# A change to a kernel

A Trainium2 kernel in raw Bass. Each change is traced through the code before it is run; then its result is given, and at the end why.

## The inputs

The reference program's inputs, by name, type and shape:

~~~text
L0_attn_hidden_states: float32 [4, 256, 512]
L0_attn_Wq: float32 [4096, 512]
L0_attn_bq: float32 [4096]
L0_attn_Wk: float32 [1024, 512]
L0_attn_bk: float32 [1024]
L0_attn_Wv: float32 [1024, 512]
L0_attn_bv: float32 [1024]
L0_attn_Wo: float32 [512, 4096]
L0_attn_M: float32 [8, 128, 128]
L0_attn_z: float32 [8, 128]
L0_ffn_W_base: float32 [512, 512]
L0_ffn_b_base: float32 [512]
L0_ffn_W_router: float32 [8, 512]
L0_ffn_A: float32 [8, 16, 512]
L0_ffn_B: float32 [8, 512, 16]
L1_attn_in_proj_w: float32 [18560, 512]
L1_attn_conv_w: float32 [10240, 1, 4]
L1_attn_conv_b: float32 [10240]
L1_attn_dt_bias: float32 [128]
L1_attn_A_log: float32 [128]
L1_attn_D: float32 [128]
L1_attn_norm_w: float32 [8192]
L1_attn_out_proj_w: float32 [512, 8192]
L1_ffn_W_up: float32 [512, 512]
L1_ffn_gate_w: float32 [4, 512]
L1_ffn_expert_bias: float32 [4]
L1_ffn_lora_A: float32 [4, 8, 512]
L1_ffn_lora_B: float32 [4, 512, 8]
~~~

## The kernel

This version passes the check below. Parts that the changes do not touch are left out, as marked.

~~~python
import concourse.bass as bass
import numpy as np
from concourse import mybir
from contextlib import ExitStack
F32 = mybir.dt.float32
F32R = mybir.dt.float32r
ALU = mybir.AluOpType
ACT = mybir.ActivationFunctionType
AX = mybir.AxisListType
P = 128
TOKENS, DIM = 1024, 512
NT = TOKENS // P
KT = DIM // P
HALF = 512
SEQS, CHUNKS = 4, 2
LN_EPS = 1e-5
AH, AG = 8, 4
DEN_EPS = 1e-6
SH, SP_, SG = 128, 64, 8
GH = SH // SG
UH = GH // 2
CT = UH * SP_ // P
INTER = SH * SP_
CONV_TILES = 2 + 2 * CT
PROJ_TILES = 2 + 4 * CT
TAPS = 4
PAR = CONV_TILES * (TAPS + 1) + 2 * 2 * CT
SSM_EPS = 1e-5
AW = 256
UNITS = SG * 2
UNIT = 2 * NT * UH + SEQS * UH
STEPS = 2 * NT
ORDER = [14, 10, 11, 15, 12, 13, 16, 17, 6, 0, 1, 7, 2, 3, 4, 5, 8, 9]
LEAD = 8
W_BUFS, WO_BUFS, ROW_BUFS = 3, CT, 4
def f(ap):
    return ap.bitcast(F32)
# ... lines 38 to 47 stand in the diff
        def sb(name, shape, dt=F32):
            return ctx.enter_context(nc.sbuf_tensor(name, shape, dt))
        x_saved = nc.dram_tensor("x_saved", (P, NT, DIM), F32, kind="Internal").ap()
        ncs_dram = nc.dram_tensor("ncs_rows", (NT, SH, P), F32, kind="Internal").ap()
        ecs_dram = nc.dram_tensor("ecs_rows", (SH, SEQS * P), F32, kind="Internal").ap()
        units_dram = nc.dram_tensor("units", (UNITS, P, UNIT), F32, kind="Internal").ap()
        bank = ctx.enter_context(nc.psum_tensor("bank", [P, 8, HALF], F32))
        ident = sb("ident", [P, P])
        xh = sb("xh", [P, KT, TOKENS], F32R)
        xl = sb("xl", [P, KT, TOKENS], F32R)
        w_bufs = sb("w_raw", [P, W_BUFS, KT, P]), sb("w_h", [P, 2, KT, P], F32R), sb("w_l", [P, 2, KT, P], F32R)
        x = sb("x", [P, NT, DIM])
        xdt = sb("xdt", [P, 2, UH * SP_])
        ssm_norm = Norm(nc, ctx, sems, "pn", x, ident, bank, xn=xdt)
# ... lines 62 to 81 stand in the diff
        def sb(name, shape, dt=F32):
            return ctx.enter_context(nc.sbuf_tensor(f"{tag}_{name}", shape, dt))
        def sem(name):
            return taken(nc, sems, (f"{tag}_{name}"))
        self.xn = sb("xn", [P, 2, DIM]) if xn is None else xn
        self.stats = sb("stats", [P, NT, 6])
        self.mv = sb("mv", [P, NT, 2])
        self.small = sb("small", [P, 6, NT])
        self.var_ready = sem("var_ready")
        self.sd_ready = sem("sd_ready")
        self.xn_ready = sem("xn_ready")
# ... lines 93 to 95 left out
        self.chain = sem("norm_chain")
    def statistics(self, nc, t):
        return nc.vector.bn_stats(self.stats[:, t, :], self.x[:, t, :])
def rsqrt_vector(nc, dve, link, small, sd_ready, waits=1):
    dve.wait_ge(sd_ready, waits)
    link(nc.vector.reciprocal(small[:, 2, :], small[:, 1, :]))
    link(nc.vector.tensor_tensor(small[:, 3, :], small[:, 2, :], small[:, 2, :], ALU.mult))
    link(nc.vector.tensor_tensor(small[:, 4, :], small[:, 3, :], small[:, 0, :], ALU.mult))
    link(nc.vector.tensor_scalar(small[:, 3, :], small[:, 4, :], -0.5, 1.5, ALU.mult, ALU.add))
    link(nc.vector.tensor_tensor(small[:, 5, :], small[:, 2, :], small[:, 3, :], ALU.mult))
def norm_vector(nc, dve, n, xh, xl, loaded=None):
    count = [0]
    def link(ins):
        count[0] += 1
        ins.then_inc(n.chain, 1)
        dve.wait_ge(n.chain, count[0])
# ... lines 112 to 117 left out
        last = nc.vector.bn_aggr(n.mv[:, t, :], n.stats[:, t, :])
# ... lines 119 to 121 left out
    link(nc.vector.scalar_tensor_tensor(out=n.small[:, 4, :], in0=n.mv[:, :, 0], scalar=-1.0,
                                        in1=n.small[:, 5, :], op0=ALU.mult, op1=ALU.mult))
    def normalise(t):
        if t >= 2:
            dve.wait_ge(n.turned, t - 1)
        nc.vector.tensor_scalar(n.xn[:, t % 2, :], n.x[:, t, :], n.small[:, 5, t:t + 1], n.small[:, 4, t:t + 1],
                                ALU.mult, ALU.add).then_inc(n.xn_ready, 1)
# ... lines 129 to 134 left out
        cols = slice(t * P, (t + 1) * P)
        nc.vector.tensor_tensor(xl[:, :, cols], n.bank[:, t % 2, :].rearrange("p (k c) -> p k c", k=KT),
                                f(xh[:, :, cols]), ALU.subtract).then_inc(n.lo_ready, 1)
def norm_scalar(nc, act, n, xh, between=None, after=None):
# ... lines 139 to 148 left out
def norm_tensor(nc, pe, n, after=None):
# ... lines 150 to 159 left out
def three_pass(nc, out, ah, al, bh, bl, first, last):
    nc.tensor.matmul(out, ah, bh, start=first, stop=False)
    nc.tensor.matmul(out, ah, bl, start=False, stop=False)
    return nc.tensor.matmul(out, al, bh, start=False, stop=last)
def attention_block(nc, sems, x, xh, xl, ident, bank, x_in, wq, bq, wo, mt, z, next_weights, next_norm):
    with ExitStack() as ctx:
        def sb(name, shape, dt=F32):
            return ctx.enter_context(nc.sbuf_tensor("a_" + name, shape, dt))
        def sem(name):
            return taken(nc, sems, ("a_" + name))
# ... lines 170 to 173 left out
        bq_sb = sb("bq", [P, AH])
        bq_neg = sb("bq_neg", [P, AH])
        z_sb = sb("z", [P, AH])
        mt_sb = sb("mt", [P, AH, P])
        wo_raw = sb("wo_raw", [P, 2, AG, DIM])
# ... lines 179 to 187 left out
        x_loaded = [sem(f"x_loaded{t}") for t in range(NT)]
# ... lines 189 to 206 left out
        out_done = sem("out_done")
        added = sem("added")
        chain = sem("chain")
# ... lines 210 to 297 left out
                def link(ins):
                    count[0] += 1
                    ins.then_inc(chain, 1)
                    dve.wait_ge(chain, count[0])
# ... lines 302 to 310 left out
                def add_out(h, t):
                    dve.wait_ge(out_done, h * NT + t + 1)
                    nc.vector.scalar_tensor_tensor(
                        out=x[:, t, :], in0=bank[:, 6 + t % 2, :], scalar=rden[:, h % 2, t:t + 1],
                        in1=x[:, t, :], op0=ALU.mult, op1=ALU.add).then_inc(added, 1)
# ... lines 316 to 380 left out
class ExpertWeights:
    def __init__(self, nc, ctx, sems, tag, w_base, w_a, w_router, w_b, bias, experts, rank):
        self.nc, self.sources = nc, (w_base, w_a, w_router, w_b, bias)
        self.experts, self.ER = experts, experts * rank
        def sb(name, shape, dt=F32):
            return ctx.enter_context(nc.sbuf_tensor(f"{tag}_{name}", shape, dt))
        self.base = [sb("wb_raw", [P, KT, DIM]), sb("wb_h", [P, KT, DIM], F32R), sb("wb_l", [P, KT, DIM], F32R)]
        self.a = [sb("wa_raw", [P, KT, AW]), sb("wa_h", [P, KT, AW], F32R), sb("wa_l", [P, KT, AW], F32R)]
        self.b = [sb("b_raw", [self.ER, DIM]), sb("b_h", [self.ER, DIM], F32R), sb("b_l", [self.ER, DIM], F32R)]
# ... lines 390 to 394 left out
    def pad(self, pool):
        self.nc.gpsimd.memset(self.a[0][:], 0.0).then_inc(self.pad_zeroed, 1)
    def load(self, sp):
        w_base, w_a, w_router, w_b, bias = self.sources
        ER, raw = self.ER, self.a[0]
        sp.wait_ge(self.pad_zeroed, 1)
        sp.dma_start(raw[:, :, 0:ER], w_a).then_inc(self.loaded, 16)
        sp.dma_start(raw[:, :, ER:ER + self.experts], w_router).then_inc(self.loaded, 16)
        sp.dma_start(self.b[0][:], w_b).then_inc(self.loaded, 16)
        sp.dma_start(self.bias[:], bias.to_broadcast([P, bias.shape[-1]])).then_inc(self.loaded, 16)
        sp.dma_start(self.base[0][:], w_base).then_inc(self.loaded, 16)
    def high(self, act):
        act.wait_ge(self.loaded, 80)
        for raw, hi, _ in (self.a, self.b, self.base):
            self.nc.scalar.activation(hi[:], raw[:], ACT.Copy).then_inc(self.w_hi, 1)
    def low(self, pool):
        for i, (raw, hi, lo) in enumerate((self.a, self.b, self.base)):
# ... lines 412 to 418 stand in the diff
        def sb(name, shape, dt=F32):
            return ctx.enter_context(nc.sbuf_tensor(f"{tag}_{name}", shape, dt))
        def sem(name):
            return taken(nc, sems, (f"{tag}_{name}"))
        hl = sb("hl", [P, NT, ER + experts])
        rank_of = sb("rank_of", [P, experts])
        sel = sb("sel", [P, 6, NT, experts])
        m = sb("m", [P, 8, NT])
        hw = sb("hw", [P, NT, ER])
        hwt_h = sb("hwt_h", [ER, 2, HALF], F32R)
        hwt_l = sb("hwt_l", [ER, 2, HALF], F32R)
        rank_ready = sem("rank_ready")
        biased = sem("biased")
        a_done = sem("a_done")
        a_read = sem("a_read")
        logits_ready = sem("logits_ready")
        probs_ready = sem("probs_ready")
        hw_ready = sem("hw_ready")
        hw_turned = sem("hw_turned")
        hwt_hi = sem("hwt_hi")
        hwt_ready = sem("hwt_ready")
        out_done = sem("out_done")
# ... lines 441 to 446 stand in the diff
                if out is not None:
                    for t in range(NT):
                        sp.wait_ge(added, t + 1)
                        sp.dma_start(out[t], x[:, t, :]).then_inc(stored, 16)
                    sp.wait_ge(stored, 16 * NT)
            @block.gpsimd
            def _(pool):
                if split_low:
                    w.low(pool)
                for e in range(experts):
                    last = nc.gpsimd.memset(rank_of[:, e:e + 1], float(experts - e))
                last.then_inc(rank_ready, 1)
                if top2:
                    pool.wait_ge(n.xn_ready, NT)
                    nc.gpsimd.tensor_tensor(x[:], x[:], bias_sb[:].unsqueeze(1).to_broadcast([P, NT, DIM]),
                                            ALU.add).then_inc(biased, 1)
            @block.scalar
            def _(act):
                def read_a(t):
                    if t >= 0:
                        act.wait_ge(a_done, t + 1)
                        nc.scalar.activation(hl[:, t, :], bank[:, 2 + t % 2, 0:ER + experts],
                                             ACT.Copy).then_inc(a_read, 1)
# ... lines 470 to 481 left out
                def link(ins):
                    count[0] += 1
                    ins.then_inc(chain, 1)
                    dve.wait_ge(chain, count[0])
# ... lines 486 to 542 left out
            def _(pe):
                def base(t):
                    pe.wait_ge(w.w_lo, 3)
                    if t >= 4:
                        pe.wait_ge(added, t - 3)
                    tok = slice(t * P, (t + 1) * P)
                    for k in range(KT):
                        three_pass(nc, bank[:, 4 + t % 4, :], xh[:, k, tok], xl[:, k, tok],
                                   wb_h[:, k, :], wb_l[:, k, :], k == 0, False)
# ... lines 552 to 573 left out
                for t in range(NT):
                    hf, cols = t // (NT // 2), slice(t % (NT // 2) * P, (t % (NT // 2) + 1) * P)
                    pe.wait_ge(hwt_ready, hf + 1)
                    three_pass(nc, bank[:, 4 + t % 4, :], hwt_h[:, hf, cols], hwt_l[:, hf, cols],
                               b_h[:], b_l[:], False, True).then_inc(out_done, 1)
                    if 4 <= t + 3 < NT:
                        base(t + 3)
def project_half(nc, bank, w_h, w_l, xh, xl, j, hf):
    cols = slice(hf * HALF, (hf + 1) * HALF)
    for k in range(KT):
# ... lines 584 to 591 stand in the diff
        return taken(nc, sems, ("m_" + name))
    CW = UH * P
    XW = UH * SP_
    CONV_PAR = CONV_TILES * (TAPS + 1)
    par_all = sb("par_all", [P, SG, PAR])
    par_conv = sb("par_conv", [P, CONV_PAR])
# ... lines 598 to 605 stand in the diff
    unit = sb("unit", [P, 2, UNIT])
    z_h = sb("z_h", [P, 2, CT, P], F32R)
# ... lines 608 to 611 left out
    sq_acc = sb("sq_acc", [P, NT, P])
    ones = sb("ones", [P, 1])
    zg = sb("zg", [P, CT, P])
    z_l = sb("z_l", [P, 2, CT, P], F32R)
    wo_raw = sb("wo_raw", [P, WO_BUFS, DIM])
    wo_h = sb("wo_h", [P, CT, DIM], F32R)
    wo_l = sb("wo_l", [P, CT, DIM], F32R)
# ... lines 619 to 627 stand in the diff
    packed = acc[:].rearrange("p t d -> p (t d)")[:, 0:UNITS * UNIT].rearrange("p (u c) -> p u c", u=UNITS)
    bias = sb("bias", [P, 1])
# ... lines 630 to 635 stand in the diff
    dt_split = sem("dt_split")
    dt_mm = sem("dt_mm")
# ... lines 638 to 642 left out
    chain = sem("chain")
# ... lines 644 to 649 left out
    x_stored = sem("x_stored")
# ... lines 651 to 661 left out
    w_split = sem("w_split")
# ... lines 663 to 669 left out
    proj_done = sem("proj_done")
# ... lines 671 to 673 left out
    gate_done = sem("gate_done")
# ... lines 675 to 693 left out
    sq_summed = sem("sq_summed")
    z_ready = sem("z_ready")
    zh_ready = sem("zh_ready")
    zl_ready = sem("zl_ready")
# ... lines 698 to 704 stand in the diff
    gate_index = {n: n - sum(is_conv[:n]) for n in range(TILES) if not is_conv[n]}
    CONVS, GATES = len(conv_index), len(gate_index)
    LEAD_CONVS, LEAD_GATES = sum(is_conv[:LEAD]), LEAD - sum(is_conv[:LEAD])
# ... lines 708 to 712 left out
    def at(g, s):
        return g * STEPS + (s + 1 + STEPS)
    def pair(g, s):
        return g * (STEPS // 2) + (s // 2 + 1 + STEPS // 2)
    def tile_at(g, m):
        return g * TILES + (m + 1 + TILES)
    def conv_at(g, m):
        return g * CONVS + ((m // TILES) * CONVS + conv_index[m % TILES] + 1 + CONVS)
    def gate_at(g, m):
        return g * GATES + ((m // TILES) * GATES + gate_index[m % TILES] + 1 + GATES)
# ... lines 723 to 732 left out
    def place(m):
# ... lines 734 to 737 left out
        return xc[:, half, j, :] if j < CT else gate[:, half, j - CT, :]
    def conv_par(m):
        j = ORDER[m % TILES]
        return (j if j < 2 + CT else j - CT) * (TAPS + 1)
    def both(m):
# ... lines 743 to 748 stand in the diff
            step(-1, s, "lead")
        for g in range(SG):
            kind = "first" if g == 0 else "last" if g == SG - 1 else "middle"
            for s in range(STEPS):
                step(g, s, kind)
    with nc.Block() as block:
        @block.sync
        def _(sp):
# ... lines 757 to 778 left out
            def load_e(g, s):
                g, s = g + s // STEPS, s % STEPS
                b, slot = s % NT // CHUNKS, s // 2 % 2
                for part in range(2):
                    sp.dma_start(e[part * SP_:(part + 1) * SP_, slot, :, :],
                                 ecs_units[g, s // NT, part, :, b].unsqueeze(0).to_broadcast([SP_, CT, P])
                                 ).then_inc(e_loaded[slot], 16)
            def load_unit(g, half):
# ... lines 787 to 792 stand in the diff
            sp.dma_start(bias[:], dt_bias).then_inc(bias_loaded, 16)
            sp.dma_start(alog[:], a_log).then_inc(bias_loaded, 16)
            sp.dma_start(par_all[:], par).then_inc(par_loaded, 16)
            sp.dma_start(x_saved, acc[:]).then_inc(x_stored, 16)
            for m in range(LEAD, LEAD + 2):
                sp.wait_ge(w_split, tile_at(-1, m))
# ... lines 799 to 801 left out
            def prepare(s):
# ... lines 803 to 810 left out
                if s == 14:
                    sp.wait_ge(exps_ready, 1)
                    sp.dma_start(ecs_dram, ecs[:].rearrange("p a b -> p (a b)")).then_inc(ecs_stored, 16)
                    sp.wait_ge(packed_ready, 3)
                    sp.dma_start(units_dram.rearrange("u p c -> p u c"), packed).then_inc(units_stored, 16)
                    sp.wait_ge(ecs_stored, 16)
                    load_e(0, 1)
                    load_e(0, 3)
# ... lines 819 to 824 stand in the diff
                        load_wo(g + half, 1 - half, k)
                if own(kind) and ahead(kind, s + ROW_BUFS):
                    sp.wait_ge(diag_done, at(g, s))
                    load_rows(g, s + ROW_BUFS)
                for m in EARLY[s] + LATE[s]:
                    if has_tile(kind, m) and has_tile(kind, m + 5):
                        sp.wait_ge(w_split, tile_at(g, m + 2))
                        sp.sem_inc(load_begun, 1)
                        load_tile(g, m + 5)
                if s % 2 == 1 and own(kind) and ahead(kind, s + 4):
                    sp.wait_ge(y_ready, at(g, s))
                    load_e(g, s + 4)
                if own(kind) and t == 3 and (half == 0 or kind != "last"):
# ... lines 838 to 843 stand in the diff
            nc.gpsimd.memset(causal[:], 1.0).then_inc(pool_built, 1)
            pool.wait_ge(pool_built, 1)
            nc.gpsimd.affine_select(out=causal[:], in_=causal[:], compare_op=ALU.is_ge, fill=0.0, base=0,
                                    pattern=[[1, P]], channel_multiplier=-1).then_inc(pool_built, 1)
            nc.gpsimd.memset(ones_row, 1.0).then_inc(ones_ready, 1)
            nc.gpsimd.memset(sq_acc[:], 0.0).then_inc(sq_zeroed, 1)
# ... lines 850 to 874 left out
            def step(g, s, kind):
# ... lines 876 to 879 left out
                if own(kind):
# ... lines 881 to 886 left out
                    pool.wait_ge(sq_pair, g * STEPS + (s + 1))
                    nc.gpsimd.tensor_tensor(sq_acc[:, t, :], sq_acc[:, t, :], ysq[:, 0, :],
                                            ALU.add).then_inc(sq_first, 1)
                    pool.wait_ge(sq_first, g * STEPS + (s + 1))
                    nc.gpsimd.tensor_tensor(sq_acc[:, t, :], sq_acc[:, t, :], ysq[:, 1, :],
# ... lines 892 to 898 stand in the diff
                act.wait_ge(w_loaded[m % W_BUFS], (g * (TILES // W_BUFS) + (m // W_BUFS + 5)) * 16)
                nc.scalar.activation(w_h[:, m % 2, :, :], w_raw[:, m % W_BUFS, :, :], ACT.Copy).then_inc(w_hi, 1)
            def evict(g, m):
                act.wait_ge(proj_done, tile_at(g, m))
# ... lines 903 to 965 left out
            def step(g, s, kind):
# ... lines 967 to 972 left out
                if own(kind) and t == 1:
                    for k in range(CT):
# ... lines 975 to 980 stand in the diff
                    nc.scalar.activation(cb_across[:], bank[:, 6, :].rearrange("p (b s) -> p b s", b=SEQS),
                                         ACT.Copy).then_inc(cb_across_ready, 1)
# ... lines 983 to 989 left out
                if own(kind):
                    act.wait_ge(y_ready, at(g, s))
                    act.wait_ge(sq_summed, at(g, s - 1))
                    nc.scalar.activation(ysq[:], y[:], ACT.Square).then_inc(sq_ready, 1)
                    act.wait_ge(z_ready, at(g, s))
                    act.wait_ge(out_done, at(g, s - 2))
                    nc.scalar.activation(z_h[:, s % 2, :, :], zg[:], ACT.Copy).then_inc(zh_ready, 1)
# ... lines 997 to 1003 stand in the diff
            def link(ins):
                count[0] += 1
                ins.then_inc(chain, 1)
                dve.wait_ge(chain, count[0])
# ... lines 1008 to 1070 left out
            def add_out(g, s):
                dve.wait_ge(out_done, at(g, s))
                dve.wait_ge(acc_zeroed, 1)
                nc.vector.tensor_tensor(acc[:, s % NT, :], acc[:, s % NT, :], bank[:, 7, :],
                                        ALU.add).then_inc(acc_added, 1)
# ... lines 1076 to 1097 left out
            def mask(g, s):
# ... lines 1099 to 1101 left out
                slot = mt[:, s % ROW_BUFS, :, :]
                nc.vector.tensor_tensor(slot, slot, cb[:, s % NT, :].unsqueeze(1).to_broadcast([P, UH, P]),
                                        ALU.mult).then_inc(mt_ready, 1)
            def step(g, s, kind):
# ... lines 1106 to 1111 stand in the diff
                    dve.wait_ge(conv_par_ready, g + 2)
# ... lines 1113 to 1130 left out
                if own(kind):
# ... lines 1132 to 1152 left out
                    dve.wait_ge(y_ready, at(g, s))
                    dve.wait_ge(zl_ready, at(g, s - 1))
                    if t == 0:
                        dve.wait_ge(gate_done, gate_at(g, half * LEAD - 1))
                    nc.vector.tensor_tensor(zg[:], y[:], gate[:, half, :, t * P:(t + 1) * P],
# ... lines 1158 to 1173 stand in the diff
                if hf == 0:
                    pe.wait_ge(w_split, tile_at(g, m))
# ... lines 1176 to 1211 left out
            def add_up(g, s):
                pe.wait_ge(zl_ready, at(g, s))
                pe.wait_ge(acc_added, at(g, s - 1))
                half, t = divmod(s, NT)
                if t == 0:
                    pe.wait_ge(wo_split, wo_at(g, half, CT - 1))
                for ct in range(CT):
                    last = three_pass(nc, bank[:, 7, :], z_h[:, s % 2, ct, :], z_l[:, s % 2, ct, :],
                                      wo_h[:, ct, :], wo_l[:, ct, :], ct == 0, ct == CT - 1)
                last.then_inc(out_done, 1)
# ... lines 1222 to 1260 left out
            def step(g, s, kind):
# ... lines 1262 to 1284 left out
                else:
                    for m in todo[:1]:
                        project(g, m, 0)
# ... lines 1288 to 1293 stand in the diff
                        project(g, m, 1)
                if s == STEPS - 2 and kind != "last":
                    pe.wait_ge(cb_ready, g * 2 + 3)
                    within(1).then_inc(cb_last_done, 1)
                    pe.wait_ge(xdt_ready, at(g, s + 1))
                    for b in range(SEQS):
                        first = b * CHUNKS * P
# ... lines 1301 to 1348 stand in the diff
    e, r, d = a.shape
    return [_by_contraction(w_base), _by_contraction(a.reshape(e * r, d)), _by_contraction(router),
            np.ascontiguousarray(b.transpose(0, 2, 1).reshape(e * r, -1)), bias.reshape(1, -1)]
def _layout(i):
    wq = i["L0_attn_Wq"].reshape(AH * AG, P, KT, P).transpose(0, 3, 2, 1)
    wo = i["L0_attn_Wo"].reshape(DIM, AH, AG, P).transpose(1, 3, 2, 0)
    w = i["L1_attn_in_proj_w"]
    tiles = w[:INTER * 2 + 2 * SG * P].reshape(-1, P, KT, P).transpose(0, 3, 2, 1)
    nx = INTER // P
    gates, xs = tiles[:nx].reshape(SG, 2 * CT, P, KT, P), tiles[nx:2 * nx].reshape(SG, 2 * CT, P, KT, P)
    bs, cs = tiles[2 * nx:2 * nx + SG, None], tiles[2 * nx + SG:, None]
    w_in = np.concatenate([bs, cs, xs[:, :CT], gates[:, :CT], xs[:, CT:], gates[:, CT:]], 1)
# ... lines 1361 to 1388 left out
    ffn = [[t[f"{tag}_{n}"] for n in ("base", "a", "router", "b", "bias")] for tag in ("f0", "f1")]
# ... lines 1390 to 1393 left out
~~~

## The check

Each version is built for the chip and then run in the instruction-level simulator with its race detector on. The run must end, and the outputs must be finite and agree with the reference within bounds. A version can fail by a data race, a semaphore race, a deadlock, NaN or inf, wrong values, a read of memory that it has not written, or a refusal by the build. The simulator fills memory that was never written with NaN and refuses most reads of bytes that still belong to an earlier tile.

## Change 1, to the kernel above

~~~diff
--- before.py
+++ after.py
@@ -38,10 +38,6 @@
 def taken(nc, sems, name):
     sems.append(nc.alloc_semaphore(name))
     return sems[-1]
-def give_back(nc, sems):
-    nc.clear_and_free_semaphores(list(sems))
-    nc.all_engine_barrier()
-    sems.clear()
 def mixer_kernel(nc, x_in, wq, bq, wo, mt, z, ffn0, ffn1, w_in, w_dt, par, dt_bias, a_log, w_out, out):
     sems = []
     with ExitStack() as ctx:
@@ -62,20 +58,13 @@
         with ExitStack() as inner:
             n = Norm(nc, inner, sems, "e0n", x, ident, bank)
             w = ExpertWeights(nc, inner, sems, "e0", *ffn0, experts=8, rank=16)
-            attention_block(nc, sems, x, xh, xl, ident, bank, x_in, wq, bq, wo, mt, z, w, n)
+            attention_sems = []
+            attention_block(nc, attention_sems, x, xh, xl, ident, bank, x_in, wq, bq, wo, mt, z, w, n)
             experts_block(nc, sems, "e0", x, xh, xl, ident, bank, w, n, experts=8, rank=16, top2=True,
-                          scaling=2.0, next_norm=ssm_norm)
-        acc, ssum = x, sb("ssum", [P, NT])
+                          scaling=2.0, next_norm=ssm_norm, finished=attention_sems)
         with ExitStack() as inner:
-            ssm_block(nc, inner, sems, ssm_norm, x_saved, ident, bank, acc, ssum, xh, xl, xdt, w_bufs, w_in, w_dt, par, dt_bias,
-                      a_log, w_out, ncs_dram, ecs_dram, units_dram)
-        give_back(nc, sems)
-        x = sb("x2", [P, NT, DIM])
-        w = ExpertWeights(nc, ctx, sems, "e1", *ffn1, experts=4, rank=8)
-        n = Norm(nc, ctx, sems, "e1n", x, ident, bank)
-        combine_block(nc, sems, x, x_saved, acc, ssum, w, n)
-        experts_block(nc, sems, "e1", x, xh, xl, ident, bank, w, n, experts=4, rank=8, top2=False, scaling=1.0,
-                      split_low=True, out=out)
+            ssm_block(nc, inner, sems, ssm_norm, x_saved, ident, bank, x, xh, xl, xdt, w_bufs, w_in, w_dt, par, dt_bias,
+                      a_log, w_out, ncs_dram, ecs_dram, units_dram, ffn1, out)
 class Norm:
     def __init__(self, nc, ctx, sems, tag, x, ident, bank, xn=None):
         self.x, self.ident, self.bank = x, ident, bank
@@ -412,7 +401,7 @@
             pool.wait_ge(self.w_hi, i + 1)
             self.nc.gpsimd.tensor_tensor(lo[:], raw[:], f(hi[:]), ALU.subtract).then_inc(self.w_lo, 1)
 def experts_block(nc, sems, tag, x, xh, xl, ident, bank, w, n, *, experts, rank, top2, scaling, split_low=False,
-                  next_norm=None, out=None):
+                  next_norm=None, out=None, finished=()):
     ER = experts * rank
     wa_h, wa_l, wb_h, wb_l, b_h, b_l, bias_sb = *w.a[1:], *w.base[1:], *w.b[1:], w.bias
     with ExitStack() as ctx:
@@ -441,6 +430,7 @@
         added = sem("added")
         stored = sem("stored")
         chain = sem("chain")
+        nc.clear_and_free_semaphores(finished)
         with nc.Block() as block:
             @block.sync
             def _(sp):
@@ -584,8 +574,8 @@
         last = three_pass(nc, bank[:, 2 * (j % 2) + hf, :], w_h[:, j % 2, k, :], w_l[:, j % 2, k, :],
                           xh[:, k, cols], xl[:, k, cols], k == 0, k == KT - 1)
     return last
-def ssm_block(nc, ctx, sems, n, x_saved, ident, bank, acc, ssum, xh, xl, xdt, w_bufs, w_in, w_dt, par, dt_bias, a_log, w_out,
-              ncs_dram, ecs_dram, units_dram):
+def ssm_block(nc, ctx, sems, n, x_saved, ident, bank, acc, xh, xl, xdt, w_bufs, w_in, w_dt, par, dt_bias, a_log, w_out,
+              ncs_dram, ecs_dram, units_dram, ffn, out):
     def sb(name, shape, dt=F32):
         return ctx.enter_context(nc.sbuf_tensor("m_" + name, shape, dt))
     def sem(name):
@@ -598,8 +588,6 @@
     par_dn = sb("par_dn", [P, PAR - CONV_PAR])
     causal = sb("causal", [P, P])
     w_raw, w_h, w_l = w_bufs
-    xc = sb("xc", [P, 2, CT, TOKENS])
-    gate = sb("gate", [P, 2, CT, TOKENS])
     cb = sb("cb", [P, NT, P])
     cb_across = sb("cb_across", [P, SEQS, P])
     mt = sb("mt", [P, ROW_BUFS, UH, P])
@@ -619,9 +607,6 @@
     ncs_units = ncs_dram.rearrange("t (g u h) s -> g u t h s", g=SG, u=2)
     ecs_units = ecs_dram.rearrange("(g u c two) (b s) -> g u two c b s", g=SG, u=2, two=2, b=SEQS)
     unit_parts = units_dram.rearrange("(g u) p c -> g u p c", g=SG)
-    b_cm, c_cm = gate[:, 0, 2, :], gate[:, 0, 3, :]
-    positive, abs_exp, recip, square = (xc[:, 1, i, :] for i in range(CT))
-    series, dt_cm, adt, ncs = (gate[:, 1, i, :] for i in range(CT))
     ecs, end, ones_row = y, zg, cb_across[:, 0, :]
     dt_raw = ysq[:].rearrange("p c l -> p (c l)")
     dt_h, dt_l = (buf[:, 0, :].rearrange("p (k h) -> p k h", k=KT) for buf in (wo_h, wo_l))
@@ -630,6 +615,42 @@
     alog = sb("alog", [P, 1])
     a_pos = sb("a_pos", [P, 1])
     neg_last = sb("neg_last", [P, SEQS])
+    with ExitStack() as earlier:
+        xc = earlier.enter_context(nc.sbuf_tensor("m_xc", [P, 2, CT, TOKENS], F32))
+        gate = earlier.enter_context(nc.sbuf_tensor("m_gate", [P, 2, CT, TOKENS], F32))
+    xeh = sb("xeh", [P, NT, KT, P], F32R)
+    sb("second_xc", [P, CT, TOKENS])
+    xel = sb("xel", [P, NT, KT, P], F32R)
+    sb("second_gate", [P, CT, TOKENS])
+    b_cm, c_cm = gate[:, 0, 2, :], gate[:, 0, 3, :]
+    positive, abs_exp, recip, square = (xc[:, 1, i, :] for i in range(CT))
+    series, dt_cm, adt, ncs = (gate[:, 1, i, :] for i in range(CT))
+    w_base, w_a, w_router, w_b, e_bias = ffn
+    E_N, E_RANK = 4, 8
+    ER = E_N * E_RANK
+    xs = xc[:, 0, :, :].rearrange("p c t -> p (c t)").rearrange("p (t d) -> p t d", t=NT)
+    def weight_parts(flat):
+        wa = flat[:, 0:KT * AW].rearrange("p (k c) -> p k c", k=KT)
+        wb = flat[:, KT * AW:KT * (AW + DIM)].rearrange("p (k c) -> p k c", k=KT)
+        return wa, wb, flat[0:ER, KT * (AW + DIM):KT * (AW + DIM) + DIM]
+    wa_raw, wb_raw, b_raw = weight_parts(gate[:, 0, :, :].rearrange("p c t -> p (c t)"))
+    wa_h, wb_h, b_h = weight_parts(xh[:].rearrange("p k t -> p (k t)"))
+    wa_l, wb_l, b_l = weight_parts(xl[:].rearrange("p k t -> p (k t)"))
+    hwt_h = z_h[0:ER, :, :, :].rearrange("p a c l -> p a (c l)")
+    hwt_l = z_l[0:ER, :, :, :].rearrange("p a c l -> p a (c l)")
+    xn = wo_raw
+    spare = w_raw[:].rearrange("p a k c -> p (a k c)")
+    used = [0]
+    def small_part(size):
+        used[0] += size
+        return spare[:, used[0] - size:used[0]]
+    hl = small_part(NT * (ER + E_N)).rearrange("p (t c) -> p t c", t=NT)
+    hw = small_part(NT * ER).rearrange("p (t c) -> p t c", t=NT)
+    sel = small_part(3 * NT * E_N).rearrange("p (i t e) -> p i t e", i=3, t=NT)
+    best = small_part(2 * NT).rearrange("p (i t) -> p i t", i=2)
+    rank_of = small_part(E_N)
+    bias_sb = small_part(E_N)
+    csmall = small_part(6 * NT).rearrange("p (i t) -> p i t", i=6)
     dt_loaded = sem("dt_loaded")
     bias_loaded = sem("bias_loaded")
     dt_hi = sem("dt_hi")
@@ -698,7 +719,33 @@
     out_done = sem("out_done")
     acc_added = sem("acc_added")
     tap_chain = sem("tap_chain")
+    xs_loaded = [sem(f"xs_loaded{i}") for i in range(2)]
+    ew_loaded = sem("ew_loaded")
+    ew_padded = sem("ew_padded")
+    ew_hi = sem("ew_hi")
+    ew_lo = sem("ew_lo")
+    rank_ready = sem("rank_ready")
     ssum_done = sem("ssum_done")
+    cvar_ready = sem("cvar_ready")
+    csd_ready = sem("csd_ready")
+    crs_ready = sem("crs_ready")
+    scaled = sem("scaled")
+    combined = sem("combined")
+    nvar_ready = sem("nvar_ready")
+    nsd_ready = sem("nsd_ready")
+    xn_ready = sem("xn_ready")
+    xn_turned = sem("xn_turned")
+    xn_hi = sem("xn_hi")
+    xn_lo = sem("xn_lo")
+    a_done = sem("a_done")
+    a_read = sem("a_read")
+    hw_ready = sem("hw_ready")
+    hw_turned = sem("hw_turned")
+    hwt_hi = sem("hwt_hi")
+    hwt_ready = sem("hwt_ready")
+    lora_done = sem("lora_done")
+    added = sem("added")
+    stored = sem("stored")
     TILES = PROJ_TILES
     is_conv = [j < 2 + CT or 2 + 2 * CT <= j < 2 + 3 * CT for j in ORDER]
     conv_index = {n: sum(is_conv[:n]) for n in range(TILES) if is_conv[n]}
@@ -743,6 +790,11 @@
         return bank[:, 2 * (m % 2):2 * (m % 2) + 2, :]
     def spread(values):
         return values.unsqueeze(2).to_broadcast([P, UH, SP_])
+    LAST = SG - 1
+    HT = NT // 2
+    SSUM_AT = AW
+    def turn_bank(t):
+        return t % 2 if t < HT else (t + 1) % 2
     def run(step, prepare):
         for s in range(NT, STEPS):
             prepare(s)
@@ -787,6 +839,20 @@
                 sp.dma_start(unit[:, half, :], unit_parts[g, half]).then_inc(unit_loaded[half], 16)
             def load_wo(g, half, k):
                 sp.dma_start(wo_raw[:, k % WO_BUFS, :], w_out[g, half * CT + k]).then_inc(wo_loaded[k % WO_BUFS], 16)
+            def load_experts():
+                sp.wait_ge(z_ready, at(LAST, NT - 1))
+                sp.wait_ge(w_split, tile_at(LAST, LEAD - 1))
+                sp.dma_start(wa_raw[:, :, 0:ER], w_a).then_inc(ew_loaded, 16)
+                sp.dma_start(wa_raw[:, :, ER:ER + E_N], w_router).then_inc(ew_loaded, 16)
+                sp.dma_start(wb_raw, w_base).then_inc(ew_loaded, 16)
+                sp.dma_start(b_raw, w_b).then_inc(ew_loaded, 16)
+                sp.dma_start(bias_sb, e_bias.to_broadcast([P, E_N])).then_inc(ew_loaded, 16)
+            def load_residual():
+                sp.wait_ge(x_stored, 16)
+                sp.wait_ge(z_ready, at(LAST, NT - 1))
+                for hf in range(2):
+                    tiles = slice(hf * HT, (hf + 1) * HT)
+                    sp.dma_start(xs[:, tiles, :], x_saved[:, tiles, :]).then_inc(xs_loaded[hf], 16)
             sp.dma_start(dt_raw, w_dt.rearrange("p k h -> p (k h)")).then_inc(dt_loaded, 16)
             for m in range(LEAD, LEAD + W_BUFS):
                 load_tile(-1, m)
@@ -819,6 +885,10 @@
                     sp.wait_ge(units_stored, 16)
             def step(g, s, kind):
                 half, t = divmod(s, NT)
+                if kind == "last" and s == NT:
+                    load_experts()
+                if kind == "last" and s == NT + ROW_BUFS:
+                    load_residual()
                 if own(kind) and t == 2 and (half == 0 or kind != "last"):
                     for k in range(WO_BUFS):
                         sp.wait_ge(wo_split, wo_at(g, half, k))
@@ -838,6 +908,10 @@
                     sp.wait_ge(xdt_ready, at(g, NT * half))
                     load_unit(g + half, 1 - half)
             run(step, prepare)
+            for t in range(NT):
+                sp.wait_ge(added, t + 1)
+                sp.dma_start(out[t], acc[:, t, :]).then_inc(stored, 16)
+            sp.wait_ge(stored, 16 * NT)
         @block.gpsimd
         def _(pool):
             nc.gpsimd.memset(ones[:], 1.0)
@@ -892,7 +966,35 @@
                                             ALU.add).then_inc(sq_summed, 1)
                 if s % 2 == 1 and ahead(kind, s + 1):
                     to_chunk_end(g, s + 1)
+                if kind == "last" and s == NT:
+                    pool.wait_ge(z_ready, at(LAST, NT - 1))
+                    nc.gpsimd.memset(wa_raw[:, :, ER + E_N:AW], 0.0).then_inc(ew_padded, 1)
+                    pool.wait_ge(w_split, tile_at(LAST, LEAD - 1))
+                    for expert in range(E_N):
+                        last = nc.gpsimd.memset(rank_of[:, expert:expert + 1], float(E_N - expert))
+                    last.then_inc(rank_ready, 1)
+                if kind == "last" and NT + 2 <= s < NT + 6:
+                    (a_low if s < NT + 4 else base_low)((s - NT) % 2)
+                if kind == "last" and s == STEPS - 2:
+                    for t in range(3):
+                        add_residual(t)
+            def a_low(i):
+                pool.wait_ge(ew_hi, 1)
+                ks = slice(2 * i, 2 * i + 2)
+                nc.gpsimd.tensor_tensor(wa_l[:, ks, :], wa_raw[:, ks, :], f(wa_h[:, ks, :]), ALU.subtract).then_inc(ew_lo, 1)
+            def base_low(k):
+                pool.wait_ge(ew_hi, 2 + k // 2)
+                nc.gpsimd.tensor_tensor(wb_l[:, k, :], wb_raw[:, k, :], f(wb_h[:, k, :]), ALU.subtract).then_inc(ew_lo, 1)
+            def add_residual(t):
+                pool.wait_ge(xs_loaded[0], 16)
+                pool.wait_ge(scaled, t + 1)
+                nc.gpsimd.tensor_tensor(acc[:, t, :], acc[:, t, :], xs[:, t, :], ALU.add).then_inc(combined, 1)
             run(step, prepare)
+            add_residual(3)
+            base_low(2)
+            base_low(3)
+            pool.wait_ge(ew_hi, 4)
+            nc.gpsimd.tensor_tensor(b_l, b_raw, f(b_h), ALU.subtract).then_inc(ew_lo, 1)
         @block.scalar
         def _(act):
             def w_high(g, m):
@@ -975,6 +1077,8 @@
                         wo_high(g, half, k)
                 if ahead(kind, s + 2):
                     decay(g, s + 2)
+                if kind == "last" and s == STEPS - 3:
+                    root_of_sums(0)
                 if s == STEPS - 1 and kind != "last":
                     act.wait_ge(cb_across_done, g + 2)
                     act.wait_ge(off_done, pair(g, s))
@@ -997,7 +1101,62 @@
                 for m in LATE[s]:
                     if has_tile(kind, m):
                         silu(g, m)
+                if kind == "last" and s == NT + 1:
+                    act.wait_ge(ew_loaded, 80)
+                    act.wait_ge(ew_padded, 1)
+                    act.wait_ge(proj_done, tile_at(LAST, LEAD - 1))
+                    nc.scalar.activation(wa_h, wa_raw, ACT.Copy).then_inc(ew_hi, 1)
+                if kind == "last" and s in (NT + 2, NT + 3):
+                    ks = slice(2 * (s % 2), 2 * (s % 2) + 2)
+                    nc.scalar.activation(wb_h[:, ks, :], wb_raw[:, ks, :], ACT.Copy).then_inc(ew_hi, 1)
+                if kind == "last" and s == NT + 4:
+                    nc.scalar.activation(b_h, b_raw, ACT.Copy).then_inc(ew_hi, 1)
+                if kind == "last" and s == STEPS - 2:
+                    act.wait_ge(crs_ready, 1)
+                    for t in range(HT):
+                        nc.scalar.activation(acc[:, t, :], acc[:, t, :], ACT.Identity,
+                                             scale=csmall[:, 5, t:t + 1]).then_inc(scaled, 1)
+            def root_of_sums(hf):
+                act.wait_ge(cvar_ready, hf + 1)
+                tiles = slice(hf * HT, (hf + 1) * HT)
+                nc.scalar.activation(csmall[:, 1, tiles], csmall[:, 0, tiles], ACT.Sqrt).then_inc(csd_ready, 1)
+            def root_of_variance(hf):
+                act.wait_ge(nvar_ready, hf + 1)
+                tiles = slice(hf * HT, (hf + 1) * HT)
+                nc.scalar.activation(n.small[:, 1, tiles], n.small[:, 0, tiles], ACT.Sqrt).then_inc(nsd_ready, 1)
+            def high(t):
+                act.wait_ge(xn_turned, t + 1)
+                nc.scalar.activation(xeh[:, t, :, :], bank[:, turn_bank(t), :].rearrange("p (k c) -> p k c", k=KT),
+                                     ACT.Copy).then_inc(xn_hi, 1)
+            def read_a(t):
+                act.wait_ge(a_done, t + 1)
+                nc.scalar.activation(hl[:, t, :], bank[:, 2 + t % 2, 0:ER + E_N], ACT.Copy).then_inc(a_read, 1)
+            def lora_high(hf):
+                act.wait_ge(hw_turned, hf + 1)
+                act.wait_ge(out_done, at(LAST, STEPS - 1))
+                nc.scalar.activation(hwt_h[:, hf, :], bank[0:ER, hf, :], ACT.Copy).then_inc(hwt_hi, 1)
             run(step, prepare)
+            root_of_variance(0)
+            high(0)
+            root_of_sums(1)
+            high(1)
+            read_a(0)
+            high(2)
+            read_a(1)
+            high(3)
+            read_a(2)
+            read_a(3)
+            root_of_variance(1)
+            lora_high(0)
+            high(4)
+            high(5)
+            read_a(4)
+            high(6)
+            read_a(5)
+            high(7)
+            read_a(6)
+            read_a(7)
+            lora_high(1)
         @block.vector
         def _(dve):
             count = [0]
@@ -1106,6 +1265,8 @@
                 half, t = divmod(s, NT)
                 if behind(kind, s - 2):
                     add_out(g, s - 2)
+                if kind == "last" and s == STEPS - 3:
+                    variance_of_sums(0)
                 if s == NT and kind != "last":
                     nc.vector.tensor_copy(par_conv[:], par_all[:, bass.ds(g + 1, 1), 0:CONV_PAR].rearrange(
                         "p a b -> p (a b)")).then_inc(conv_par_ready, 1)
@@ -1158,16 +1319,117 @@
                                             ALU.mult).then_inc(z_ready, 1)
                 if ahead(kind, s + 2):
                     mask(g, s + 2)
+                if kind == "last" and s == STEPS - 3:
+                    sums_to_scale(0)
                 if s == STEPS - 1 and kind != "last":
                     times_dt(g, s + 1)
                 for m in LATE[s]:
                     if has_tile(kind, m):
                         taps(g, m)
+            def variance_of_sums(hf):
+                tiles = slice(hf * HT, (hf + 1) * HT)
+                dve.wait_ge(ssum_done, hf + 1)
+                dve.wait_ge(w_split, tile_at(LAST, LEAD - 1))
+                nc.vector.tensor_scalar(csmall[:, 0, tiles], bank[:, 2, SSUM_AT:][:, tiles], 1.0 / INTER, SSM_EPS,
+                                        ALU.mult, ALU.add).then_inc(cvar_ready, 1)
+            def sums_to_scale(hf):
+                tiles = slice(hf * HT, (hf + 1) * HT)
+                rsqrt_vector(nc, dve, link, csmall[:, :, tiles], csd_ready, hf + 1)
+                dve.sem_inc(crs_ready, 1)
+            def statistics(t):
+                dve.wait_ge(combined, t + 1)
+                return n.statistics(nc, t)
+            def variance(hf, last):
+                link(last)
+                for t in range(hf * HT, (hf + 1) * HT):
+                    last = nc.vector.bn_aggr(n.mv[:, t, :], n.stats[:, t, :])
+                link(last)
+                tiles = slice(hf * HT, (hf + 1) * HT)
+                nc.vector.tensor_scalar(n.small[:, 0, tiles], n.mv[:, tiles, 1], LN_EPS, None,
+                                        ALU.add).then_inc(nvar_ready, 1)
+            def variance_to_scale(hf):
+                tiles = slice(hf * HT, (hf + 1) * HT)
+                rsqrt_vector(nc, dve, link, n.small[:, :, tiles], nsd_ready, hf + 1)
+                link(nc.vector.scalar_tensor_tensor(out=n.small[:, 4, tiles], in0=n.mv[:, tiles, 0], scalar=-1.0,
+                                                    in1=n.small[:, 5, tiles], op0=ALU.mult, op1=ALU.mult))
+            def normalise(t):
+                if t >= HT:
+                    dve.wait_ge(xn_turned, t - HT + 1)
+                nc.vector.tensor_scalar(xn[:, t % HT, :], acc[:, t, :], n.small[:, 5, t:t + 1], n.small[:, 4, t:t + 1],
+                                        ALU.mult, ALU.add).then_inc(xn_ready, 1)
+            def low(t):
+                dve.wait_ge(xn_hi, t + 1)
+                dve.wait_ge(ew_lo, min(t + 1, 7))
+                nc.vector.tensor_tensor(xel[:, t, :, :], bank[:, turn_bank(t), :].rearrange("p (k c) -> p k c", k=KT),
+                                        f(xeh[:, t, :, :]), ALU.subtract).then_inc(xn_lo, 1)
+            def combine(t):
+                dve.wait_ge(xs_loaded[1], 16)
+                dve.wait_ge(acc_added, at(LAST, NT + t))
+                nc.vector.scalar_tensor_tensor(out=acc[:, t, :], in0=acc[:, t, :], scalar=csmall[:, 5, t:t + 1],
+                                               in1=xs[:, t, :], op0=ALU.mult, op1=ALU.add).then_inc(combined, 1)
+            def choose(hf):
+                tiles = slice(hf * HT, (hf + 1) * HT)
+                ranks = rank_of.unsqueeze(1).to_broadcast([P, HT, E_N])
+                p, marked, onehot = (sel[:, i, tiles, :] for i in range(3))
+                dve.wait_ge(a_read, (hf + 1) * HT)
+                dve.wait_ge(rank_ready, 1)
+                dve.wait_ge(ew_loaded, 80)
+                link(nc.vector.tensor_tensor(p, hl[:, tiles, ER:ER + E_N],
+                                             bias_sb.unsqueeze(1).to_broadcast([P, HT, E_N]), ALU.add))
+                link(nc.vector.tensor_reduce(best[:, 0, tiles], p, AX.X, ALU.max))
+                link(nc.vector.tensor_tensor(marked, p, best[:, 0, tiles].unsqueeze(2).to_broadcast([P, HT, E_N]),
+                                             ALU.is_equal))
+                link(nc.vector.tensor_tensor(marked, marked, ranks, ALU.mult))
+                link(nc.vector.tensor_reduce(best[:, 1, tiles], marked, AX.X, ALU.max))
+                link(nc.vector.tensor_tensor(onehot, ranks, best[:, 1, tiles].unsqueeze(2).to_broadcast([P, HT, E_N]),
+                                             ALU.is_equal))
+                for t in range(hf * HT, (hf + 1) * HT):
+                    nc.vector.tensor_tensor(hw[:, t, :].rearrange("p (e r) -> p e r", e=E_N),
+                                            hl[:, t, 0:ER].rearrange("p (e r) -> p e r", e=E_N),
+                                            sel[:, 2, t, :].unsqueeze(2).to_broadcast([P, E_N, E_RANK]),
+                                            ALU.mult).then_inc(hw_ready, 1)
+            def lora_low(hf):
+                dve.wait_ge(hwt_hi, hf + 1)
+                nc.vector.tensor_tensor(hwt_l[:, hf, :], bank[0:ER, hf, :], f(hwt_h[:, hf, :]),
+                                        ALU.subtract).then_inc(hwt_ready, 1)
+            def add_experts(t):
+                dve.wait_ge(lora_done, t + 1)
+                nc.vector.tensor_tensor(acc[:, t, :], acc[:, t, :], bank[:, 4 + t % 4, :], ALU.add).then_inc(added, 1)
             run(step, prepare)
-            add_out(SG - 1, STEPS - 2)
-            add_out(SG - 1, STEPS - 1)
-            dve.wait_ge(ssum_done, 1)
-            nc.vector.tensor_copy(ssum[:], bank[:, 3, 0:NT])
+            statistics(0)
+            statistics(1)
+            add_out(LAST, STEPS - 2)
+            statistics(2)
+            variance(0, statistics(3))
+            variance_to_scale(0)
+            for t in range(HT):
+                normalise(t)
+            add_out(LAST, STEPS - 1)
+            low(0)
+            variance_of_sums(1)
+            low(1)
+            sums_to_scale(1)
+            combine(4)
+            combine(5)
+            low(2)
+            combine(6)
+            low(3)
+            combine(7)
+            for t in range(HT, NT):
+                last = statistics(t)
+            variance(1, last)
+            choose(0)
+            variance_to_scale(1)
+            for t in range(HT, NT):
+                normalise(t)
+            lora_low(0)
+            for t in range(HT, NT):
+                low(t)
+                add_experts(t - HT)
+            choose(1)
+            lora_low(1)
+            for t in range(HT, NT):
+                add_experts(t)
         @block.tensor
         def _(pe):
             def project(g, m, hf):
@@ -1288,6 +1550,8 @@
                         project(g, m, 1)
                 if behind(kind, s - 1):
                     add_up(g, s - 1)
+                if kind == "last" and s == STEPS - 4:
+                    sums(0)
                 if s != STEPS - 1:
                     for m in todo[1:]:
                         project(g, m, 0)
@@ -1301,48 +1565,82 @@
                         last = nc.tensor.matmul(bank[:, 6, b * P:(b + 1) * P], b_cm[:, first:first + P],
                                                 c_cm[:, first + P:first + 2 * P], start=True, stop=True)
                     last.then_inc(cb_across_done, 1)
+            def sums(hf):
+                pe.wait_ge(sq_summed, at(LAST, NT + (hf + 1) * HT - 1))
+                pe.wait_ge(gate_done, gate_at(LAST, LEAD - 1))
+                for t in range(hf * HT, (hf + 1) * HT):
+                    last = nc.tensor.matmul(bank[:, 2, SSUM_AT + t:SSUM_AT + t + 1], sq_acc[:, t, :], ones[:],
+                                            start=True, stop=True)
+                last.then_inc(ssum_done, 1)
+            def turn_norm(t):
+                pe.wait_ge(xn_ready, t + 1)
+                if t == HT + 1:
+                    pe.wait_ge(hwt_ready, 1)
+                elif t >= 2:
+                    pe.wait_ge(xn_lo, t if t == HT else t - 1)
+                for k in range(KT):
+                    last = nc.tensor.transpose(bank[:, turn_bank(t), k * P:(k + 1) * P],
+                                               xn[:, t % HT, k * P:(k + 1) * P], ident[:])
+                last.then_inc(xn_turned, 1)
+            def products(t):
+                pe.wait_ge(xn_lo, t + 1)
+                pe.wait_ge(ew_lo, 2)
+                if t >= 2:
+                    pe.wait_ge(a_read, t - 1)
+                for k in range(KT):
+                    last = three_pass(nc, bank[:, 2 + t % 2, 0:AW], xeh[:, t, k, :], xel[:, t, k, :],
+                                      wa_h[:, k, :], wa_l[:, k, :], k == 0, k == KT - 1)
+                last.then_inc(a_done, 1)
+            def base(t):
+                pe.wait_ge(ew_lo, 6)
+                if t == 3:
+                    pe.wait_ge(acc_added, at(LAST, STEPS - 1))
+                if t >= HT:
+                    pe.wait_ge(added, t - HT + 1)
+                for k in range(KT):
+                    three_pass(nc, bank[:, 4 + t % 4, :], xeh[:, t, k, :], xel[:, t, k, :],
+                               wb_h[:, k, :], wb_l[:, k, :], k == 0, False)
+            def turn_lora(hf):
+                pe.wait_ge(hw_ready, (hf + 1) * HT)
+                pe.wait_ge(xn_lo, HT - 1 if hf == 0 else NT - 1)
+                for q in range(HT):
+                    last = nc.tensor.transpose(bank[0:ER, hf, q * P:(q + 1) * P], hw[:, hf * HT + q, :], ident[:])
+                last.then_inc(hw_turned, 1)
+            def lora(t):
+                hf, cols = t // HT, slice(t % HT * P, (t % HT + 1) * P)
+                pe.wait_ge(hwt_ready, hf + 1)
+                pe.wait_ge(ew_lo, 7)
+                three_pass(nc, bank[:, 4 + t % 4, :], hwt_h[:, hf, cols], hwt_l[:, hf, cols],
+                           b_h, b_l, False, True).then_inc(lora_done, 1)
             run(step, prepare)
-            add_up(SG - 1, STEPS - 1)
-            pe.wait_ge(sq_summed, at(SG - 1, STEPS - 1))
-            for t in range(NT):
-                last = nc.tensor.matmul(bank[:, 3, t:t + 1], sq_acc[:, t, :], ones[:], start=True, stop=True)
-            last.then_inc(ssum_done, 1)
-def combine_block(nc, sems, x, x_saved, acc, ssum, next_weights, next_norm):
-    with ExitStack() as ctx:
-        small = ctx.enter_context(nc.sbuf_tensor("c_small", [P, 6, NT], F32))
-        x_loaded = [taken(nc, sems, f"c_x_loaded{t}") for t in range(NT)]
-        var_ready = taken(nc, sems, ("c_var_ready"))
-        sd_ready = taken(nc, sems, ("c_sd_ready"))
-        chain = taken(nc, sems, ("c_chain"))
-        with nc.Block() as block:
-            @block.sync
-            def _(sp):
-                for t in range(NT):
-                    sp.dma_start(x[:, t, :], x_saved[:, t, :]).then_inc(x_loaded[t], 16)
-                next_weights.load(sp)
-            @block.gpsimd
-            def _(pool):
-                next_weights.pad(pool)
-            @block.scalar
-            def _(act):
-                act.wait_ge(var_ready, 1)
-                nc.scalar.activation(small[:, 1, :], small[:, 0, :], ACT.Sqrt).then_inc(sd_ready, 1)
-                next_weights.high(act)
-            @block.vector
-            def _(dve):
-                count = [0]
-                def link(ins):
-                    count[0] += 1
-                    ins.then_inc(chain, 1)
-                    dve.wait_ge(chain, count[0])
-                nc.vector.tensor_scalar(small[:, 0, :], ssum[:], 1.0 / INTER, SSM_EPS, ALU.mult,
-                                        ALU.add).then_inc(var_ready, 1)
-                rsqrt_vector(nc, dve, link, small, sd_ready)
-                for t in range(NT):
-                    dve.wait_ge(x_loaded[t], 16)
-                    link(nc.vector.scalar_tensor_tensor(out=x[:, t, :], in0=acc[:, t, :], scalar=small[:, 5, t:t + 1],
-                                                        in1=x[:, t, :], op0=ALU.mult, op1=ALU.add))
-                    next_norm.statistics(nc, t)
+            add_up(LAST, STEPS - 1)
+            sums(1)
+            turn_norm(0)
+            turn_norm(1)
+            products(0)
+            turn_norm(2)
+            products(1)
+            turn_norm(3)
+            products(2)
+            products(3)
+            for t in range(HT):
+                base(t)
+            turn_lora(0)
+            turn_norm(4)
+            for t in range(HT):
+                lora(t)
+            turn_norm(5)
+            products(4)
+            turn_norm(6)
+            products(5)
+            turn_norm(7)
+            products(6)
+            products(7)
+            for t in range(HT, NT):
+                base(t)
+            turn_lora(1)
+            for t in range(HT, NT):
+                lora(t)
 def _by_contraction(w):
     return np.ascontiguousarray(w.T.reshape(-1, P, w.shape[0]).transpose(1, 0, 2))
 def _experts(w_base, a, router, b, bias):
~~~

### Trace

1. Hunks in order.
- `give_back` is removed with its clear and barrier.
- `mixer_kernel`: attention semaphores get their own list; `x2`, `ssum`, `combine_block` and the second `experts_block` go.
- `experts_block` gains `finished` and `clear_and_free_semaphores(finished)`.
- `ssm_block`: `xc` and `gate` are allocated and released; `xeh`, `second_xc`, `xel`, `second_gate` follow. Views are laid over `xc`, `gate`, `xh`, `xl`, `z_h`, `z_l`, `wo_raw`, `w_raw`.
- 27 new semaphores; `SSUM_AT = 256`; `turn_bank`.
- Sync: `load_experts` (s=8), `load_residual` (s=12), stores from `acc`.
- Pool: pad, `rank_of`, `a_low`, `base_low`, `add_residual`.
- Scalar: high copies, roots, scaling of `acc`, `high`, `read_a`, `lora_high`.
- Vector: `variance_of_sums` on bank 2, norm, `low`, `combine`, `choose`, `add_experts`.
- Tensor: `sums` moves from bank 3 to bank 2; `turn_norm` (banks 0, 1), `products` (2, 3), `base` and `lora` (4 to 7), `turn_lora` (0, 1).

2. Semaphores. The total grows by 27 and shrinks by the attention list, whose size is left out; no sum can be formed. The bodies of `clear_and_free_semaphores` and of the `Block` exit are left out too. The freed semaphores can first be taken again in `ssm_block`, one whole block later. `ew_loaded` is waited only at 80, five DMAs of 16, and each `xs_loaded[hf]` has one DMA. `combined` has two incrementers: pool gives 1 to 4, and DVE's `combine(4)` follows `statistics(3)`, which waited for 4. Each value has one source.

3. Aliases. GH=16, UH=8, CT=4, so a half of `xc` is 4×1024×4 = 16384 bytes, and so is `xeh`. Allocated in the same order, `xeh` lies on `xc[:, 0]` (that is `xs`) and `xel` on `gate[:, 0]`; the allocator is left out. Does `high(t)` overwrite `xs[:, t]` before it is added? It waits `xn_turned ≥ t+1`, which follows `xn_ready`, which follows `statistics(t)` with `combined ≥ t+1`. The residual tile is consumed by then. `xel[:, t]` covers elements 512t to 512t+511 of the raw weights: `wa_raw` 0–1023, `wb_raw` 1024–3071, `b_raw` 3072–3583. Pool increments `ew_lo` in the order `a_low(0)`, `a_low(1)`, `base_low(0..3)`, `b_l`, giving 1 to 7. `low(t)` waits `min(t + 1, 7)`: t=0 needs 1, t=2 needs 3, t=6 needs 7. Each matches the part overwritten.

4. Writers before first reads. `wa_raw` columns 0:32 and 32:36 come by DMA and 36:256 by memset; the copy waits `ew_loaded 80` and `ew_padded 1`. `xeh` and `xel` are written under their own names by `high` and `low` before `products(t)` passes `xn_lo ≥ t+1`. The small parts end at 288+256+96+16+4+4+48 = 712 of 1536 elements of `w_raw`; `bias_sb`, `rank_of` and `csmall` are written behind `w_split ≥ tile_at(LAST, 7)`. `wa_h` overwrites `xh` behind `proj_done`. `hwt_h` overwrites `z_h` behind `out_done at(LAST, 15)`. `normalise(0)` overwrites `wo_raw` after `add_out(LAST, 14)`, whose `out_done` follows the half-1 `wo_split` wait at s=8. The other readers of `xc[:, 0]` and `gate[:, 0]` in the last group are left out. Pool touches no PSUM, and each DVE instruction has at most one PSUM input.

5. The chain inside the loop. PE s=12 runs `sums(0)` behind `sq_summed at(LAST, 11)`. DVE s=13 runs `add_out(LAST, 11)`, then `variance_of_sums(0)`; ACT s=13 takes the root; DVE ends s=13 with `sums_to_scale(0)` and `crs_ready`. ACT s=14 scales tiles 0 to 3, pool s=14 adds tiles 0 to 2, and tile 3 after the loop. Each wait points to an earlier step or to an instruction of the same step that needs nothing from behind the wait, so the printed lines form no cycle.

6. The tail for deadlock. `low(4)` needs `ew_lo 5` from pool's tail, which depends on `xs_loaded[0]` (already waited for at s=14), `scaled 4` and `ew_hi`. `turn_lora(0)` needs `hw_ready 4` from `choose(0)`, which needs `a_read 4` from `products(3)`, which needs `low(3)`; that stands earlier on DVE. `add_experts(0)` needs `lora(0)`, behind `turn_norm(4)`, which needs `xn_ready 5` and `xn_lo 4`, both earlier on DVE. `base(4)` needs `added 1`, given before `low(5)`. Every wait is reachable.

7. Banks 0 and 1. `turn_bank` gives 0,1,0,1,1,0,1,0. `turn_norm(2)` waits `xn_lo 1`, the read of bank 0 by `low(0)`. `turn_lora(0)` on bank 0 waits `xn_lo 3`, that is `low(2)`. `turn_norm(4)` on bank 1 waits `xn_lo 4`. `turn_norm(5)` on bank 0 waits `hwt_ready 1`. `turn_norm(7)` waits `xn_lo 6`, and `turn_lora(1)` on bank 1 waits `xn_lo 7`, that is `low(6)`. `low` follows `high` through `xn_hi`. These accesses are chained throughout.

8. Banks 4 to 7. `base(3)` takes bank 7 behind `acc_added at(LAST, 15)`; `base(t ≥ 4)` waits `added ≥ t-3`. Each open group has its own bank, and the `start=True` matmuls in between go to banks 0 to 3, so no accumulation is lost. Most of the loop's readers of banks 4 to 6 are left out.

9. Bank 2, first half. `sums(0)` writes columns 256:260 behind `gate_done`; DVE reads them behind `ssum_done 1`. `sums(1)` writes 260:264 behind `sq_summed at(LAST, 15)`, which descends from DVE work of step 15, after the linked `sums_to_scale(0)` that itself depended on that read. No overlap arises here.

10. Bank 2, second half. DVE's tail runs `low(0)`, then `variance_of_sums(1)`, which reads `bank[:, 2, SSUM_AT:][:, tiles]`, columns 260:264 on all 128 partitions, behind `ssum_done 2` and `w_split`. PE's tail runs `turn_norm(0)`, `turn_norm(1)`, `products(0)`. `products(0)` writes `bank[:, 2 + t % 2, 0:AW]`, bank 2, in 12 matmuls, and waits only `xn_lo ≥ 1` and `ew_lo ≥ 2`. Is the write ordered with the read? `xn_lo` reaches 1 when `low(0)` completes, the instruction just before the read. `turn_norm(1)` waits only `xn_ready 2`, earlier still. PE never waits on `cvar_ready`, and the read does not wait on `a_done`. The completion of `low(0)` thus releases PE onto bank 2 while DVE goes on to its read of that bank. The columns are disjoint, 0:256 against 260:264, so the sums themselves survive: `start=True` clears bits, not data. The Trainium skill, page "PSUM — Partial Sum Buffer", states that a TensorE write and a VectorE read on one bank and quadrant collide even at disjoint columns, and that guarding goes by bank, not by address. This pair is an unordered bank conflict.

11. The remaining users of banks 2 and 3. `read_a(0)` follows `root_of_sums(1)`, which waited `cvar_ready 2`, so ACT and DVE are apart. `products(t ≥ 2)` waits `a_read ≥ t-1`. Only t=0 is exposed.

12. Weighing. No printed line gives a build refusal, a cycle, an ambiguous wait or an unwritten read. The missing order in step 10 holds on every schedule, so it ranks first. A pass is possible only if the race detector compares addresses and not banks, since the values would be right. A refusal over the released `xc` and `gate` rests on unseen behaviour. The forecast is a data race in the form of a conflict on PSUM bank 2 between `products(0)` and `variance_of_sums(1)`.

Verdict before the run: it fails with a data race (chance of passing: 27 in 100).

### Result

The version failed with a data race.

~~~text
PsumBankConflict: PSUM bank conflict (core 0): PE WRITE(bank) and the earlier DVE READ(bank) both use PSUM bank 2, partitions 0-31, and nothing orders them: the earlier instruction is DVE instruction #1796 and engine PE is only synchronized with DVE instructions through #1795.
Prior Instruction I-12131 : DVE TensorScalarPtr wait:S[m_w_split]>=152 out=[dt.float32@w_raw_set+668:[[1536, 128], [1, 4]]] in=[dt.float32@bank_set+1284:[[4096, 128], [1, 4]], 0.0001220703125, 0.00001] op0=AluOpType.mult reverse0=False op1=AluOpType.add reverse1=False apply_transpose=False is_tensor_scalar_addr=False is_scalar_tensor_tensor=False is_tensor_tensor_scan=False negate_second_output=False  update:S[m_cvar_ready]++1
Current Instruction I-20603 :  PE Matmult wait:S[m_ew_lo]>=2 out=[dt.float32@bank_set+1024:[[4096, 128], [1, 256]]] in=[dt.float32r@xh_set:[[4096, 128], [1, 256]], dt.float32r@m_xeh_set:[[4096, 128], [1, 128]]] start_tensor_calc=True stop_tensor_calc=False tile_size=(128, 128) tile_position=(0, 0) 
~~~

## Trying a fix

Step 10 found this fault. I-20603 is the first matmul of `products(0)`, writing columns 0:256 of bank 2 behind `m_ew_lo` >= 2; I-12131, DVE #1796, is the read in `variance_of_sums(1)`. PE knows DVE only through #1795, `low(0)`. A repair makes `products(0)` wait for `cvar_ready` 2.

~~~diff
--- before.py
+++ after.py
@@ -1584,4 +1584,6 @@
                 last.then_inc(xn_turned, 1)
             def products(t):
+                if t == 0:
+                    pe.wait_ge(cvar_ready, 2)
                 pe.wait_ge(xn_lo, t + 1)
                 pe.wait_ge(ew_lo, 2)
~~~

`cvar_ready` reaches 2 only when `variance_of_sums(1)` completes, so its bank read ends before the write. That read needs `sums(1)`, `low(0)` and DVE work before them; PE has issued `sums(1)` and `turn_norm(0)` before `products(0)`, so no cycle arises. Later uses of bank 2 follow in PE order or behind `a_done` or `a_read`. The remaining risk is a second conflict in the tail against left-out lines of the loop, or in the overlaid buffers, that the first stop hid. Chance of passing: 80 in 100.

The patched version passed the check.

The run confirms that the wait on `cvar_ready` orders the bank 2 pair and that no further fault shows in the simulator; the patched version was not run on a chip. The patch cures the fault. It holds PE at `products(0)`, and so the PE work behind it, until the read has completed. Placing `variance_of_sums(1)` before `low(0)` would be another place to mend, since `products(0)` already waits for `xn_lo` 1; that was not run.

## Why change 1 failed

The rule, applied by the message and stated in the Trainium skill, page "PSUM — Partial Sum Buffer": two engines on one bank and quadrant need an order even at disjoint columns.

Before the change the sums sat in bank 3, the `ssum` copy ended the block, and `give_back` followed with its barrier before any matmul of the second `experts_block`.

A chip would be harmed when the two overlap: that page reports a collision error and wrong data for the reader (not run).

The trace in hindsight. Step 10 decided the case and holds: it named the pair, the bank and the increment that releases PE. The message settles the doubt of step 12: the detector compares banks, not addresses. The build also accepted the released `xc` and `gate` and the semaphore total. Steps 2, 3, 4 and 8 rested on left-out lines: the clear of `finished`, the placement of `xeh` and `xel`, and readers in the loop of the aliased buffers and of banks 4 to 6. The patched version keeps the change's lines there and passes, which closes them for the simulator only.

To carry over. When a small result is parked in spare columns of a PSUM bank that a matmul also writes, check that every matmul into that bank is ordered, before or after, against the instruction that reads the parked columns, wherever the two share a quadrant. For a matmul that comes later, a wait on the reader's increment does it. Disjoint columns of one bank and quadrant give no protection, and a wait on the reader's predecessor does not cover the read.
